# A change to a kernel

A Trainium2 kernel in raw Bass. Each change is traced through the code before it is run; then its result is given, and at the end why.

## The inputs

From the reference program:

~~~python
kernel_name = 'mk_flamingo_gated_d1_seqx_r8_75d11d'
~~~

The reference program's inputs, by name, type and shape:

~~~text
x: float32 [4, 512, 128]
ctx_1024: float32 [4, 77, 128]
mask_BxS2_bk0: bool [4, 77]
g_xattn: float32 [1]
g_ffn: float32 [1]
L0_xattn_W_Q: float32 [128, 128]
L0_xattn_b_Q: float32 [128]
L0_xattn_W_K: float32 [128, 128]
L0_xattn_b_K: float32 [128]
L0_xattn_W_V: float32 [128, 128]
L0_xattn_b_V: float32 [128]
L0_xattn_W_O: float32 [128, 128]
L0_xattn_b_O: float32 [128]
L0_ffn_Wr: float32 [128, 8]
L0_ffn_Wg: float32 [8, 128, 64]
L0_ffn_Wu: float32 [8, 128, 64]
L0_ffn_Wd: float32 [8, 64, 128]
L0_ffn_Sg: float32 [128, 128]
L0_ffn_Su: float32 [128, 128]
L0_ffn_Sd: float32 [128, 128]
L0_ffn_expert_bias: float32 [8]
~~~

## The kernel

This version passes the check below. Parts that the changes do not touch are left out, as marked.

~~~python
from contextlib import ExitStack
import concourse.bass as bass
from concourse import mybir
F32 = mybir.dt.float32
F32R = mybir.dt.float32r
U8 = mybir.dt.uint8
ALU = mybir.AluOpType
ACT = mybir.ActivationFunctionType
AX = mybir.AxisListType
P = 128
B = 4
S = 512
D = 128
NT = S // P
H = 16
DH = D // H
LK = 77
G = 4
HG = H // G
GR = HG * DH
TERMS = 3
KR = TERMS * GR
MR = 2 * HG
GK = HG * LK
HALF = 2 * GK
NC = 5
CH = 2 * NC
GS = 436
E = 8
FE = 64
EC = E * FE // P
FC = EC + 1
EPS = 1e-5
QB = 3
PR = 4
HR = 4
LAG = 2
CHUNKS = CH * B
FFN = FC * B
MAXIMA = G * NT
MAX_RUNS = [(MAXIMA // 2, 0, [3, 3, 2]), (0, 3, [3, 3, 3, 3, 2, 2]), (0, 10, [3, 3, 2, 2, 2, 2, 2]), (0, 20, [3, 3, 2, 2, 2, 2, 2])]
def chunk_rows(c):
    return min(P, HALF - P * c)
def kx_parts(half, c):
    parts = []
    if P * c < GK:
        parts.append((2 * half, 2 * half * GS + P * c))
    if P * c + chunk_rows(c) > GK:
        parts.append((2 * half + 1, 2 * half * GS + P + P * c))
    return parts
STEP = {
    "ln1_stats": [None, None, 0, 7], "ln1_apply": [None, None, 1, 9],
    "t1": [None, None, 2, 12], "xnt": [None, None, 2, 12], "q": [None, None, 3, 13],
    "qh": [None, None, 3, 13], "ql": [None, None, 4, 14],
    "k": [None, None, 4, 14], "kx": [None, 1, 5, 15], "v": [None, 3, 6, 16], "vr": [0, 4, 7, 17],
    "split_max": [2, 8, 16, 26], "mt": [3, 8, 17, 27],
    "inverse0": [7, 17, 27, 37], "normalise0": [8, 18, 28, 38], "inverse1": [12, 22, 32, None], "normalise1": [13, 23, 33, 42],
    "project": [14, 24, 34, 44], "residual": [15, 25, 35, 45], "ln2": [17, 27, 37, 46], "t2": [18, 28, 38, 47],
    "x2h": [18, 28, 38, 47], "x2l": [19, 29, 39, 47], "logits": [20, 30, 40, 48], "sum": [21, 31, 41, 48], "pick": [21, 31, 44, 49],
    "weights": [24, 34, 47, 52], "rt": [26, 36, 49, 54],
    "indicator": [8, 18],
    "wo": [1], "bo": [3], "bias": [4],
}
KX_BESIDE = [None, 4, 1, 1]
def due(stage, step):
    return [b for b, at in enumerate(STEP[stage]) if at == step]
def max_due(step):
    pairs = []
    for b, (before, start, run) in enumerate(MAX_RUNS):
        if start <= step < start + len(run):
            done = before + sum(run[:step - start])
            pairs += [(b, n) for n in range(done, done + run[step - start])]
    return pairs
def repeats_due(step):
    return [(b, i) for b in range(B) for i in range(3) if STEP["vr"][b] is not None and STEP["vr"][b] + i == step]
def drain_order():
    order = [("k", 0)] + [("mx", 0, n) for n in range(MAXIMA // 2)] + [("first_mt",), ("k", 1), ("v", 0)]
    for step in range(CHUNKS + FFN):
        if step >= CHUNKS:
            order.append(("up", step - CHUNKS))
        order += [("mx", b, n) for b, n in max_due(step)]
        for stage in ("mt", "k", "v"):
            order += [(stage, b) for b in due(stage, step)]
        order += [("vr", b, i) for b, i in repeats_due(step)]
        order += [("rt", b) for b in due("rt", step)]
    return order
DRAIN = {use: n for n, use in enumerate(drain_order())}
CHUNK_ORDER = [FC - 1] + list(range(EC))
def build(nc, x, ctx, mask, mask_t, g_att, g_ffn, w_q, b_q, b_qx, w_k, b_k, w_v, b_v, w_o, b_o,
          w_r, w_g, w_u, w_d, s_g, s_u, s_d, e_bias, out):
    with ExitStack() as stack:
        def sb(name, shape, dt=F32):
            return stack.enter_context(nc.sbuf_tensor(name, shape, dt))
        def ps(name):
            return stack.enter_context(nc.psum_tensor(name, [P, 512], F32))
        def sem(name):
            return stack.enter_context(nc.semaphore(name))
        X = sb("X", [P, B, NT, D])
        XR = sb("XR", [P, B, NT, D])
        CTX = sb("CTX", [LK, B, D])
        MASK8 = sb("MASK8", [LK, B, LK], U8); MASKT = sb("MASKT", [LK, B], U8)
        WQ = sb("WQ", [D, D]); WK = sb("WK", [D, D]); WV = sb("WV", [D, D]); WO = sb("WO", [D, D])
        BQ = sb("BQ", [D, 1]); BV = sb("BV", [D, 1]); BO = sb("BO", [P, D])
        BK = sb("BK", [KR, G]); BQX = sb("BQX", [KR, G])
        GATES = sb("GATES", [P, 2]); TG = sb("TG", [P, 2])
        WR = sb("WR", [D, E]); EB = sb("EB", [P, E])
        WGU = sb("WGU", [D, 2, FC * P])
        WD = sb("WD", [P, FC, D])
        ID = sb("ID", [P, P])
        NEG_HALF = sb("NEG_HALF", [P, NT]); EULER = sb("EULER", [P, NT])
        RANK = sb("RANK", [P, E])
        WKX = sb("WKX", [D, G, TERMS, GR])
        WOG = sb("WOG", [D, D])
        BVB = sb("BVB", [D, P])
        BIAS = sb("BIAS", [P, D])
        SEL = sb("SEL", [LK, 3, LK], F32R)
        BD = sb("BD", [P, NC, H // 2, DH])
        MK = sb("MK", [KR, HG])
        MI = sb("MI", [P, HG])
        MIH = sb("MIH", [H, H // 2])
        SELE0 = sb("SELE0", [2 * E, E])
        SELE = sb("SELE", [2 * E, E, FE], F32R)
        WGUH = sb("WGUH", [D, 2, FC * P], F32R); WGUL = sb("WGUL", [D, 2, FC * P], F32R)
        WRX = sb("WRX", [D, 2, E], F32R)
        WDG = sb("WDG", [P, FC, D])
        INV = sb("INV", [LK, B, LK]); RV = sb("RV", [LK, B])
        NV = sb("NV", [LK, B]); NV1 = sb("NV1", [LK, B]); RNV = sb("RNV", [LK, B])
        VC = sb("VC", [LK, B]); ALLM = sb("ALLM", [LK, B]); VE = sb("VE", [LK, B])
        AI = sb("AI", [LK, B, 2, LK])
        CT = sb("CT", [D, B, 2, LK])
        ST1 = sb("ST1", [P, B, NT, 6]); MV1 = sb("MV1", [P, B, NT, 2])
        VE1 = sb("VE1", [P, B, NT]); RS1 = sb("RS1", [P, B, NT])
        XN = sb("XN", [P, 2, NT, D]); XNT = sb("XNT", [D, 2, S])
        QH = sb("QH", [D, 2, S], F32R); QL = sb("QL", [D, 2, S], F32R)
        QX = sb("QX", [KR + MR, QB, G, S], F32R)
        KF = sb("KF", [KR, 2, G, LK]); KS = sb("KS", [KR, 2, G, LK], F32R)
        KX = sb("KX", [KR + MR, QB, G * GS], F32R)
        VF = sb("VF", [LK, 2, 2, D // 2])
        VRH = sb("VRH", [LK, 2, 4, D // 2], F32R); VRL = sb("VRL", [LK, 2, 2, D // 2], F32R)
        VBD = sb("VBD", [P, QB, NC, 2, P])
        MX = sb("MX", [P, B, NT, H])
        MHL = sb("MHL", [P, B, NT, G, 2, HG], F32R)
        MT = sb("MT", [2 * H, 2, S], F32R)
        PROB = sb("PROB", [P, PR, S])
        LD = sb("LD", [P, S]); RD = sb("RD", [P, S])
        AT = sb("AT", [D, S])
# ... lines 147 to 150 left out
        WQX = PROB[:, 0, 0:TERMS * D].rearrange("p (g j r) -> p g j r", g=G, j=TERMS)
        LG = sb("LG", [P, B, NT, E]); LG2 = sb("LG2", [P, B, NT, E])
        EQ = sb("EQ", [P, B, 2, NT, E]); CA = sb("CA", [P, B, 2, NT, E]); OH = sb("OH", [P, B, 2, NT, E])
        M12 = sb("M12", [P, B, 2, NT]); RK = sb("RK", [P, B, 2, NT])
        DM = sb("DM", [P, B, NT]); EX = sb("EX", [P, B, NT]); SM = sb("SM", [P, B, NT])
        W1 = sb("W1", [P, B, NT]); W2 = sb("W2", [P, B, NT])
        RA = sb("RA", [P, B, NT, E]); RB = sb("RB", [P, B, NT, E]); RW = sb("RW", [P, B, NT, E])
        RHL = sb("RHL", [P, B, NT, 2, E], F32R)
        RWT = sb("RWT", [2 * E, B, S], F32R)
        MT0, IND = RWT[:, B - 2:B], X2L[0:H].rearrange("p b s -> p (b s)")[:, S:S + HALF]
        AR = sb("AR", [P, 2, S])
        SL, HID, OUT = XNT, PROB, XN
# ... lines 163 to 172 left out
        d_q = [sem(f"d_q{b}") for b in range(B)]
# ... lines 174 to 180 left out
        prep = sem("prep")
        var1_ready = sem("var1_ready"); xn_ready = sem("xn_ready"); ql_ready = sem("ql_ready")
        ct_ready = sem("ct_ready"); ks_ready = sem("ks_ready"); vr_ready = sem("vr_ready")
        vbd_ready = sem("vbd_ready"); mhl_ready = sem("mhl_ready");
# ... lines 185 to 189 left out
        ar_ready = sem("ar_ready"); out_ready = sem("out_ready")
        wqx_ready = sem("wqx_ready"); q0h_ready = sem("q0h_ready"); q0l_ready = sem("q0l_ready")
        ct_done = sem("ct_done"); q0_done = sem("q0_done")
        tanh_ready = sem("tanh_ready"); ind_ready = sem("ind_ready")
        xnt_ready = sem("xnt_ready"); qh_ready = sem("qh_ready"); kx_ready = sem("kx_ready")
        exp_ready = sem("exp_ready"); ln_ready = sem("ln_ready"); rd_ready = sem("rd_ready")
        x2h_ready = sem("x2h_ready"); silu_ready = sem("silu_ready")
# ... lines 197 to 200 left out
        gate_done = sem("gate_done"); rw_done = sem("rw_done"); y_chunk = sem("y_chunk"); y_done = sem("y_done")
        PREP_MK, PREP_MI, PREP_MIH, PREP_SELE0, PREP_SEL, PREP_SELE, PREP_AI, PREP_AI2, PREP_WO, PREP_BVB = range(1, 11)
        CONST_ID, CONST_PAD, CONST_BD, CONST_RANK = 1, 2, 4, 5
        Q0_BANK = [sring[0], sring[1], acc[0], acc[1]]
        block = stack.enter_context(nc.Block())
        def tok(ap, b):
            return ap.rearrange("b (p t) d -> b p t d", t=NT)[b]
        def col(ap):
            return ap.rearrange("(p o) -> p o", o=1)
        def on_all(ap, n):
            return ap.rearrange("(o k) -> o k", o=1).to_broadcast([n, ap.shape[0]])
        @block.sync
        def _(sp):
            sp.dma_start(X[:, 0], tok(x, 0)).then_inc(d_x[0], 16)
            sp.dma_start(MASK8[:], mask.rearrange("(o b) k -> o b k", o=1).to_broadcast([LK, B, LK])).then_inc(d_mask, 16)
            sp.dma_start(MASKT[:], mask_t).then_inc(d_mask, 16)
            sp.dma_start(CTX[:], ctx.rearrange("b k d -> k b d")).then_inc(d_ctx, 16)
            sp.dma_start(X[:, 1], tok(x, 1)).then_inc(d_x[1], 16)
            sp.dma_start(WV[:], w_v).then_inc(d_wv, 16)
            sp.dma_start(BQ[:], col(b_q)).then_inc(d_bq1, 16)
            sp.dma_start(X[:, 2], tok(x, 2)).then_inc(d_x[2], 16)
            sp.dma_start(X[:, 3], tok(x, 3)).then_inc(d_x[3], 16)
            def send_q(b):
                if b >= QB:
                    sp.wait_ge(s_done, CH * (b - QB + 1))
                sp.wait_ge(qh_ready, b)
                sp.wait_ge(ql_ready, b)
                for g in range(G):
                    rows = slice(GR * g, GR * g + GR)
                    for term, src in enumerate((QH, QH, QL)):
                        sp.dma_start(QX[GR * term:GR * term + GR, b % QB, g, :].bitcast(F32),
                                     src[rows, b % 2, :].bitcast(F32)).then_inc(d_q[b], 16)
            def send_max(b):
                if b >= QB:
                    sp.wait_ge(s_done, CH * (b - QB + 1))
                sp.wait_ge(drained, DRAIN[("mt", b)] + 1)
                for g in range(G):
                    sp.dma_start(QX[KR:KR + MR, b % QB, g, :].bitcast(F32),
                                 MT[MR * g:MR * g + MR, b % 2, :].bitcast(F32)).then_inc(d_m[b], 16)
            sp.dma_start(WGU[:, 0, 0:EC * P].rearrange("d (e f) -> d e f", e=E), w_g.rearrange("e d f -> d e f")).then_inc(d_ffn, 16)
            sp.dma_start(WGU[:, 1, 0:EC * P].rearrange("d (e f) -> d e f", e=E), w_u.rearrange("e d f -> d e f")).then_inc(d_ffn, 16)
            sp.dma_start(WGU[:, 0, EC * P:], s_g).then_inc(d_ffn, 16)
            sp.dma_start(WGU[:, 1, EC * P:], s_u).then_inc(d_ffn, 16)
            sp.dma_start(WD[:, 0:EC, :], w_d.rearrange("(c e) f d -> (e f) c d", c=EC)).then_inc(d_ffn, 16)
            sp.dma_start(WD[:, EC, :], s_d).then_inc(d_ffn, 16)
            sp.dma_start(WR[:], w_r).then_inc(d_ffn, 16)
            send_q(1)
            for now in range(CHUNKS):
                for b in due("q", now):
                    send_q(b)
                for b in due("mt", now):
                    if b > 0:
                        send_max(b)
            for b in range(B):
                sp.wait_ge(out_ready, b + 1)
                sp.dma_start(tok(out, b), OUT[:, b % 2]).then_inc(d_out[b], 16)
            for b in range(B):
                sp.wait_ge(d_out[b], 16)
        @block.gpsimd
        def _(pool):
            steps = [0]
            def step(ins):
                steps[0] += 1
                ins.then_inc(pool_step, 1)
                pool.wait_ge(pool_step, steps[0])
# ... lines 266 to 269 left out
            step(pool.memset(EULER[:], 2.718281828459045))
            for term in range(TERMS):
                pool.dma_start(BK[GR * term:GR * term + GR, :], b_k).then_inc(d_bk, 16)
            def rstd(mv, ve, rs, b, ready):
                step(pool.tensor_scalar(ve[:, b], mv[:, b, :, 1], EPS, None, ALU.add))
                pool.tensor_tensor(rs[:, b], ve[:, b], NEG_HALF[:], ALU.pow).then_inc(ready, 1)
# ... lines 276 to 297 left out
            def residual_bias(b):
                pool.wait_ge(d_x[b], 16)
                pool.wait_ge(bias_ready, 1)
                pool.tensor_tensor(XR[:, b], X[:, b], BIAS[:].unsqueeze(1).to_broadcast([P, NT, D]), ALU.add).then_inc(xb_ready, 1)
# ... lines 302 to 325 left out
        def _(act):
# ... lines 327 to 329 left out
            for term in range(TERMS):
                act.dma_start(BQX[GR * term:GR * term + GR, :], b_qx).then_inc(d_bq, 16)
            def repeated(wx, w):
                return act.activation(wx, w[:].rearrange("p (g r) -> p g r", g=G).unsqueeze(2).to_broadcast([D, G, TERMS, GR]), ACT.Copy)
# ... lines 334 to 336 left out
            repeated(WKX[:], WK).then_inc(wqx_ready, 1)
            def xnt(b):
                act.wait_ge(t1_done, b + 1)
                if b == 2:
                    act.wait_ge(q0_done, G)
                if b == 3:
                    act.wait_ge(q_done, 1)
                act.activation(XNT[:, b % 2], pre[:], ACT.Copy).then_inc(xnt_ready, 1)
            def qh(b):
                act.wait_ge(q_done, b)
                if b >= 3:
                    act.wait_ge(d_q[b - 2], 16 * TERMS * G)
                act.activation(QH[:, b % 2], pre[:], ACT.Identity, bias=BQ[:]).then_inc(qh_ready, 1)
            def first_context(pair):
                act.wait_ge(ct_done, pair + 1)
                act.activation(CT[:, 2 * pair:2 * pair + 2].rearrange("p b a k -> p (b a k)"), post[:, 0:4 * LK], ACT.Copy).then_inc(ct_ready, 1)
            def first_queries(g):
                act.wait_ge(q0_done, g + 1)
                act.activation(QX[0:KR, 0, g], Q0_BANK[g][0:KR, :], ACT.Identity, bias=BQX[:, g:g + 1]).then_inc(q0h_ready, 1)
            def indicator(s):
                act.activation(KX[KR:KR + MR, s].rearrange("p (g c) -> p g c", g=G)[:, :, 0:GK]
                               .rearrange("p g (h k) -> p g h k", h=HG),
                               MI[KR:KR + MR, :].unsqueeze(1).unsqueeze(3).to_broadcast([MR, G, HG, LK]),
                               ACT.Copy).then_inc(ind_ready, 1)
            def kx(b, heads=range(HG)):
                act.wait_ge(ks_ready, b + 1)
                if b >= QB:
                    act.wait_ge(s_done, CH * (b - QB + 1))
                for h in heads:
                    act.activation(KX[0:KR, b % QB].rearrange("p (g c) -> p g c", g=G)[:, :, LK * h:LK * h + LK],
                                   KS[:, b % 2].bitcast(F32), ACT.Copy, scale=MK[:, h:h + 1]).then_inc(kx_ready, 1)
            def exp(n):
                rows = chunk_rows(n % NC)
                act.wait_ge(s_done, n + 1)
                if n >= PR:
                    act.wait_ge(pv_done, n - PR + 1)
                act.activation(PROB[0:rows, n % PR], sring[n % 2][0:rows, :], ACT.Exp, scale=DH ** -0.5).then_inc(exp_ready, 1)
            def inverse(b, half):
                n = 2 * b + half
                num, den = (slice(0, 64), slice(64, P)) if half == 0 else (slice(64, P), slice(0, 64))
                act.wait_ge(pv_done, NC * (n + 1))
                act.activation(LD[num], acc[n % 2][den, :], ACT.Ln).then_inc(ln_ready, 1)
                act.wait_ge(ln_ready, n + 1)
                if n >= 2:
                    act.wait_ge(at_ready, n - 1)
                act.activation(RD[num], LD[num], ACT.Exp, scale=-1.0).then_inc(rd_ready, 1)
            def x2h(b):
                act.wait_ge(t2_done, b + 1)
                act.activation(X2H[:, b], post[:], ACT.Copy).then_inc(x2h_ready, 1)
            xnt(0)
            act.wait_ge(d_bq, 48)
            first_queries(0)
            first_context(0)
            first_queries(1)
            kx(0)
            first_queries(2)
            first_queries(3)
            xnt(1)
            act.wait_ge(d_bq1, 16)
            qh(1)
            act.wait_ge(prep, PREP_MIH)
            act.activation(IND.rearrange("p (h k) -> p h k", k=LK), MIH[:].unsqueeze(2).to_broadcast([H, H // 2, LK]), ACT.Copy).then_inc(ind_ready, 1)
            indicator(1)
            first_context(1)
            act.wait_ge(d_gate, 32)
            act.activation(TG[:], GATES[:], ACT.Tanh).then_inc(tanh_ready, 1)
            nc.scalar.preload_act_table_set("natural_log_exp_and_others")
            def silu(n):
                act.wait_ge(gate_done, n + 1)
                if n >= 2:
                    act.wait_ge(drained, DRAIN[("up", n - 2)] + 1)
                act.activation(SL[:, n % 2], sring[n % 2][:], ACT.Silu).then_inc(silu_ready, 1)
            for now in range(CHUNKS + FFN):
                if now < CHUNKS:
                    exp(now)
                else:
                    silu(now - CHUNKS)
                for half in range(2):
                    for b in due(f"inverse{half}", now):
                        inverse(b, half)
                for b in due("xnt", now):
                    xnt(b)
                for b in due("qh", now):
                    qh(b)
                for b in range(1, B):
                    if 0 <= now - STEP["kx"][b] < HG // KX_BESIDE[b]:
                        first = KX_BESIDE[b] * (now - STEP["kx"][b])
                        kx(b, range(first, first + KX_BESIDE[b]))
# ... lines 425 to 429 left out
        def _(v):
            steps = [0]
            def step(ins):
                steps[0] += 1
                ins.then_inc(dve, 1)
                v.wait_ge(dve, steps[0])
            def mark(ins):
                steps[0] += 1
                ins.then_inc(dve, 1)
                return steps[0]
            def stats(src, st, mv, b, ready):
                for t in range(NT):
                    m = mark(v.bn_stats(st[:, b, t], src[:, b, t]))
                v.wait_ge(dve, m)
                for t in range(NT):
                    last = v.bn_aggr(mv[:, b, t], st[:, b, t])
                    if t < NT - 1:
                        mark(last)
                last.then_inc(ready, 1)
            def ln1_stats(b):
                v.wait_ge(d_x[b], 16)
                stats(X, ST1, MV1, b, var1_ready)
            def ln1_apply(b):
                v.wait_ge(rs1_ready, b + 1)
                if b >= 2:
                    v.wait_ge(t1_done, b - 1)
                for t in range(NT):
                    v.tensor_scalar(XN[:, b % 2, t], X[:, b, t], MV1[:, b, t, 0:1], RS1[:, b, t:t + 1],
                                    ALU.subtract, ALU.mult).then_inc(xn_ready, 1)
            def ql(b):
                v.wait_ge(q_done, b)
                v.wait_ge(qh_ready, b)
                if b >= 3:
                    v.wait_ge(d_q[b - 2], 16 * TERMS * G)
                v.scalar_tensor_tensor(QL[:, b % 2], pre[:], BQ[:], QH[:, b % 2].bitcast(F32), ALU.add, ALU.subtract).then_inc(ql_ready, 1)
            def first_queries(g):
                lo = slice(2 * GR, KR)
                v.wait_ge(q0h_ready, g + 1)
                v.scalar_tensor_tensor(QX[lo, 0, g], Q0_BANK[g][lo, :], BQX[lo, g:g + 1], QX[lo, 0, g].bitcast(F32),
                                       ALU.add, ALU.subtract).then_inc(q0l_ready, 1)
            def full(use):
                v.wait_ge(filled, DRAIN[use] + 1)
                return dring[DRAIN[use] % 2]
            def keys_k(b):
                bank = full(("k", b))
                v.tensor_tensor(KF[:, b % 2], bank[0:KR, 0:GK].rearrange("p (g k) -> p g k", g=G),
                                BK[:].unsqueeze(2).to_broadcast([KR, G, LK]), ALU.add).then_inc(drained, 1)
                v.wait_ge(drained, DRAIN[("k", b)] + 1)
                if b >= 2:
                    v.wait_ge(kx_ready, HG * (b - 1))
                step(v.tensor_copy(KS[:, b % 2], KF[:, b % 2]))
                lo = slice(GR, 2 * GR)
                v.tensor_tensor(KS[lo, b % 2], KF[lo, b % 2], KS[lo, b % 2].bitcast(F32), ALU.subtract).then_inc(ks_ready, 1)
            def keys_v(b):
                bank = full(("v", b))
                v.tensor_scalar(VF[:, b % 2], bank[0:LK, 0:D].rearrange("p (a c) -> p a c", a=2), VE[:, b:b + 1], None, ALU.mult).then_inc(drained, 1)
                v.wait_ge(drained, DRAIN[("v", b)] + 1)
                if b >= 2:
                    v.wait_ge(filled, DRAIN[("vr", b - 2, 2)] + 1)
                mark(v.tensor_copy(VRH[:, b % 2, 0:4:3], VF[:, b % 2]))
                step(v.tensor_copy(VRH[:, b % 2, 1:3], VE[:, b:b + 1].unsqueeze(2).to_broadcast([LK, 2, D // 2])))
                v.tensor_tensor(VRL[:, b % 2], VF[:, b % 2], VRH[:, b % 2, 0:4:3].bitcast(F32), ALU.subtract).then_inc(vr_ready, 1)
            def keys_vr(b, i):
# ... lines 493 to 496 left out
                v.tensor_tensor(VBD[:, b % QB, first:last].rearrange("p c a (t n) -> p c (a t) n", t=2),
                                bank[:, 0:(last - first) * 2 * P].rearrange("p (c q n) -> p c q n", q=4, n=P // 2),
                                BD[:, first:last].rearrange("p c h d -> p c (h d)").unsqueeze(2).to_broadcast([P, last - first, 4, P // 2]),
                                ALU.mult).then_inc(drained, 1)
            def maximum(b, n):
                bank = full(("mx", b, n))
                g, t = n // NT, n % NT
                v.tensor_reduce(MX[:, b, t, HG * g:HG * g + HG], bank[:, 0:GK].rearrange("p (h k) -> p h k", k=LK), AX.X, ALU.max).then_inc(drained, 1)
            def split_max(b):
                v.wait_ge(drained, DRAIN[("mx", b, MAXIMA - 1)] + 1)
                mx = MX[:, b].rearrange("p t (g r) -> p (t g) r", g=G)
                hl = MHL[:, b].rearrange("p t g m r -> p (t g) m r")
                step(v.tensor_scalar(hl[:, :, 0, :], mx, -1.0, None, ALU.mult))
                v.scalar_tensor_tensor(hl[:, :, 1, :], mx, -1.0, hl[:, :, 0, :].bitcast(F32), ALU.mult, ALU.subtract).then_inc(mhl_ready, 1)
            def split_first_max(half):
                v.wait_ge(drained, DRAIN[("mx", 0, MAXIMA // 2 * (half + 1) - 1)] + 1)
                groups = range(G // 2 * half, G // 2 * (half + 1))
                for g in groups:
                    m = mark(v.tensor_scalar(MHL[:, 0, :, g, 0], MX[:, 0, :, HG * g:HG * g + HG], -1.0, None, ALU.mult))
                v.wait_ge(dve, m)
                for g in groups:
                    v.scalar_tensor_tensor(MHL[:, 0, :, g, 1], MX[:, 0, :, HG * g:HG * g + HG], -1.0, MHL[:, 0, :, g, 0].bitcast(F32),
                                           ALU.mult, ALU.subtract).then_inc(mhl_ready, 1)
            def first_max_rows(half):
                bank = full(("mt", 0) if half else ("first_mt",))
                v.tensor_copy(MT0[:, half], bank[0:H, :]).then_inc(drained, 1)
            def max_rows(b):
                bank = full(("mt", b))
                if b == 3:
                    v.wait_ge(d_m[1], 16 * G)
                v.tensor_copy(MT[:, b % 2], bank[0:2 * H, :]).then_inc(drained, 1)
            def normalise(b, half):
                n = 2 * b + half
                num, den = (slice(0, 64), slice(64, P)) if half == 0 else (slice(64, P), slice(0, 64))
                if n < 2 * B - 1:
                    v.wait_ge(rd_ready, n + 1)
                else:
                    v.wait_ge(pv_done, NC * (n + 1))
                    v.wait_ge(at_ready, n - 1)
                    step(v.reciprocal(RD[num], acc[n % 2][den, :]))
                if b >= 1:
                    v.wait_ge(o_done, b)
                v.tensor_tensor(AT[num], acc[n % 2][num, :], RD[num], ALU.mult).then_inc(at_ready, 1)
            def residual(b):
                v.wait_ge(o_done, b + 1)
                v.wait_ge(xb_ready, b + 1)
                v.tensor_tensor(XR[:, b].rearrange("p t d -> p (t d)"), post[:], XR[:, b].rearrange("p t d -> p (t d)"), ALU.add).then_inc(x1_ready, 1)
                v.wait_ge(x1_ready, b + 1)
                stats(XR, ST2, MV2, b, var2_ready)
            def ln2_apply(b):
                v.wait_ge(rs2_ready, b + 1)
                if b >= 1:
                    v.wait_ge(t2_done, b)
                for t in range(NT):
                    v.tensor_scalar(XN2[:, t], XR[:, b, t], MV2[:, b, t, 0:1], RS2[:, b, t:t + 1],
                                    ALU.subtract, ALU.mult).then_inc(xn2_ready, 1)
            def x2l(b):
                v.wait_ge(x2h_ready, b + 1)
                v.tensor_tensor(X2L[:, b], post[:], X2H[:, b].bitcast(F32), ALU.subtract).then_inc(x2l_ready, 1)
            def over_experts(a):
                return a.unsqueeze(2).to_broadcast([P, NT, E])
            def over_tiles(a):
                return a.unsqueeze(1).to_broadcast([P, NT, E])
            def pick(b, k, logits):
                step(v.tensor_reduce(M12[:, b, k], logits, AX.X, ALU.max))
                step(v.tensor_tensor(EQ[:, b, k], logits, over_experts(M12[:, b, k]), ALU.is_equal))
                step(v.tensor_tensor(CA[:, b, k], EQ[:, b, k], over_tiles(RANK[:]), ALU.mult))
                step(v.tensor_reduce(RK[:, b, k], CA[:, b, k], AX.X, ALU.max))
                step(v.tensor_tensor(OH[:, b, k], over_tiles(RANK[:]), over_experts(RK[:, b, k]), ALU.is_equal))
            def logit_sum(b):
                v.wait_ge(lg_done, b + 1)
                v.tensor_reduce(LG2[:, b], post[:, 0:NT * 2 * E].rearrange("p (t m e) -> p t e m", t=NT, m=2), AX.X, ALU.add).then_inc(lg_ready, 1)
            def route_pick(b):
                v.wait_ge(lg_ready, b + 1)
                v.wait_ge(const_ready, CONST_RANK)
                step(v.tensor_tensor(LG[:, b], LG2[:, b], over_tiles(EB[:]), ALU.add))
                pick(b, 0, LG[:, b])
                step(v.scalar_tensor_tensor(LG2[:, b], OH[:, b, 0], -3.0e38, LG[:, b], ALU.mult, ALU.add))
                pick(b, 1, LG2[:, b])
                v.tensor_tensor(DM[:, b], M12[:, b, 1], M12[:, b, 0], ALU.subtract).then_inc(dm_ready, 1)
            def route_weights(b):
                v.wait_ge(ex_ready, b + 1)
                step(v.tensor_scalar(SM[:, b], EX[:, b], 1.0, None, ALU.add))
                step(v.reciprocal(W1[:, b], SM[:, b]))
                step(v.tensor_tensor(W2[:, b], EX[:, b], W1[:, b], ALU.mult))
                mark(v.tensor_tensor(RA[:, b], OH[:, b, 0], over_experts(W1[:, b]), ALU.mult))
                step(v.tensor_tensor(RB[:, b], OH[:, b, 1], over_experts(W2[:, b]), ALU.mult))
                step(v.tensor_tensor(RW[:, b], RA[:, b], RB[:, b], ALU.add))
                step(v.tensor_copy(RHL[:, b, :, 0], RW[:, b]))
                v.tensor_tensor(RHL[:, b, :, 1], RW[:, b], RHL[:, b, :, 0].bitcast(F32), ALU.subtract).then_inc(rhl_ready, 1)
            def finish_rows(b):
                v.wait_ge(y_done, b + 1)
                if b >= 2:
                    v.wait_ge(d_out[b - 2], 16)
                bank = y_bank[b % 2]
                v.tensor_tensor(OUT[:, b % 2].rearrange("p t d -> p (t d)"), bank[:], XR[:, b].rearrange("p t d -> p (t d)"), ALU.add).then_inc(out_ready, 1)
            v.wait_ge(const_ready, CONST_ID)
            v.tensor_reduce(MK[:], ID[0:KR, 0:KR].rearrange("p (j h d) -> p h j d", j=TERMS, h=HG), AX.XY, ALU.add).then_inc(prep, 1)
            v.tensor_reduce(MI[KR:KR + MR], ID[KR:KR + MR, KR:KR + MR].rearrange("p (j h) -> p h j", h=HG), AX.X, ALU.add).then_inc(prep, 1)
            v.tensor_reduce(MIH[:].rearrange("p (g h) -> p g h", h=HG), ID[0:H, 0:H].rearrange("p (g j h) -> p g h j", h=HG, j=2), AX.X, ALU.add).then_inc(prep, 1)
            v.tensor_reduce(SELE0[:], ID[0:2 * E, 0:2 * E].rearrange("p (j e) -> p e j", j=2), AX.X, ALU.add).then_inc(prep, 1)
            v.tensor_copy(SEL[:], ID[0:LK, 0:LK].unsqueeze(1).to_broadcast([LK, 3, LK])).then_inc(prep, 1)
            v.wait_ge(prep, PREP_SELE0)
            v.tensor_copy(SELE[:], SELE0[:].unsqueeze(2).to_broadcast([2 * E, E, FE])).then_inc(prep, 1)
            ln1_stats(0)
            v.wait_ge(d_mask, 32)
# ... lines 603 to 613 left out
            def mixing(b0, b1):
                for b in range(b0, b1):
                    mark_a = mark(v.scalar_tensor_tensor(AI[:, b, 0], ID[0:LK, 0:LK], VC[:, b:b + 1], ID[0:LK, 0:LK], ALU.mult, ALU.mult))
                v.wait_ge(dve, mark_a)
                for b in range(b0, b1):
                    last = v.scalar_tensor_tensor(AI[:, b, 0], INV[:, b], RV[:, b:b + 1], AI[:, b, 0], ALU.mult, ALU.add)
                    if b < b1 - 1:
                        mark(last)
                last.then_inc(prep, 1)
            mixing(0, 2)
            ln1_stats(1)
            mixing(2, B)
            mark(v.tensor_tensor(VE[:], VC[:], ALLM[:], ALU.add))
            first_queries(0)
            ln1_apply(1)
            v.wait_ge(d_bk, 48)
            keys_k(0)
            first_queries(1)
            for n in range(MAXIMA // 2):
                maximum(0, n)
            split_first_max(0)
            first_queries(2)
            first_max_rows(0)
            first_queries(3)
            keys_k(1)
            keys_v(0)
            ql(1)
            v.wait_ge(const_ready, CONST_BD)
            def hidden(n):
                c, b = CHUNK_ORDER[n % FC], n // FC
                bank = full(("up", n))
                if n < HR:
                    v.wait_ge(pv_done, CHUNKS - HR + n + 1)
                elif (n - HR) % FC < FC - 1:
                    v.wait_ge(y_chunk, (n - HR) - (n - HR) // FC + 1)
                else:
                    v.wait_ge(y_done, (n - HR) // FC + 1)
                v.wait_ge(silu_ready, n + 1)
                if c == FC - 1:
                    v.tensor_tensor(HID[:, n % HR], SL[:, n % 2], bank[:], ALU.mult).then_inc(drained, 1)
                else:
                    v.wait_ge(rw_done, EC * b + c + 1)
                    v.tensor_tensor(AR[:, n % 2], SL[:, n % 2], rw_bank[:], ALU.mult).then_inc(ar_ready, 1)
                    v.wait_ge(ar_ready, EC * b + c + 1)
                    v.tensor_tensor(HID[:, n % HR], AR[:, n % 2], bank[:], ALU.mult).then_inc(drained, 1)
            for now in range(CHUNKS + FFN):
                if now >= CHUNKS:
                    hidden(now - CHUNKS)
                for half in range(2):
                    for b in due(f"normalise{half}", now):
                        normalise(b, half)
                for b, n in max_due(now):
                    maximum(b, n)
                for b in due("split_max", now):
                    if b == 0:
                        split_first_max(1)
                    else:
                        split_max(b)
                for b in due("ql", now):
                    ql(b)
                for _ in due("wo", now):
                    v.wait_ge(tanh_ready, 1)
                    v.wait_ge(d_att, 64)
                    v.tensor_scalar(WOG[:], WO[:], TG[:, 0:1], None, ALU.mult).then_inc(prep, 1)
                    v.tensor_copy(BVB[:], BV[:].to_broadcast([D, P])).then_inc(prep, 1)
                for _ in due("bias", now):
                    v.wait_ge(bo_done, 1)
                    v.scalar_tensor_tensor(BIAS[:], BO[:], TG[:, 0:1], post[:, 0:D], ALU.mult, ALU.add).then_inc(bias_ready, 1)
                for b in due("mt", now):
                    if b == 0:
                        first_max_rows(1)
                    else:
                        max_rows(b)
                for b in due("k", now):
# ... lines 688 to 698 left out
                for b in due("ln1_stats", now):
                    ln1_stats(b)
                for b in due("ln1_apply", now):
                    ln1_apply(b)
                for b in due("sum", now):
                    logit_sum(b)
                for b in due("pick", now):
                    route_pick(b)
                for b in due("weights", now):
                    route_weights(b)
                for b in due("rt", now):
                    v.tensor_copy(RWT[:, b], full(("rt", b))[0:2 * E, :]).then_inc(drained, 1)
                if now > CHUNKS + FC and (now - CHUNKS) % FC == LAG:
                    finish_rows((now - CHUNKS) // FC - 1)
            finish_rows(B - 1)
        @block.tensor
        def _(pe):
            def drained_bank(use):
                n = DRAIN[use]
                if n >= 2:
                    pe.wait_ge(drained, n - 1)
                return dring[n % 2]
            def t1(b):
                pe.wait_ge(xn_ready, NT * (b + 1))
                if b == 1:
                    pe.wait_ge(xnt_ready, 1)
                if b >= 2:
                    pe.wait_ge(qh_ready, b - 1)
                    pe.wait_ge(ql_ready, b - 1)
                for t in range(NT):
                    last = pe.transpose(pre[:, P * t:P * t + P], XN[:, b % 2, t], ID[:])
                last.then_inc(t1_done, 1)
            def q(b):
                pe.wait_ge(xnt_ready, b + 1)
                pe.matmul(pre[:], WQ[:], XNT[:, b % 2], start=True, stop=True).then_inc(q_done, 1)
            def context(pair):
                if pair > 0:
                    pe.wait_ge(ct_ready, pair)
                for b in (2 * pair, 2 * pair + 1):
                    at = 2 * LK * (b - 2 * pair)
                    last = pe.matmul(post[:, at:at + 2 * LK], CTX[:, b], AI[:, b].rearrange("p a k -> p (a k)"), start=True, stop=True)
                last.then_inc(ct_done, 1)
            def first_queries(g):
                pe.matmul(Q0_BANK[g][0:KR, :], WQX[:, g].rearrange("p j r -> p (j r)"), XNT[:, 0], start=True, stop=True).then_inc(q0_done, 1)
            def keys_k(b):
                bank = drained_bank(("k", b))
                pe.wait_ge(ct_ready, b // 2 + 1)
                for g in range(G):
                    last = pe.matmul(bank[0:KR, LK * g:LK * g + LK], WKX[:, g].rearrange("p a r -> p (a r)"), CT[:, b, 0],
                                     start=True, stop=True)
                last.then_inc(filled, 1)
            def keys_v(b):
                bank = drained_bank(("v", b))
                pe.matmul(bank[0:LK, 0:D], CT[:, b, 1], WV[:], start=True, stop=True).then_inc(filled, 1)
            def keys_vr(b, i):
                bank = drained_bank(("vr", b, i))
                pe.wait_ge(vr_ready, b + 1)
                sel = SEL[:].rearrange("p a k -> p (a k)")
                for c in range(2 * i, min(2 * i + 2, NC)):
                    at = P * c % LK
                    both = bank[:, 2 * P * (c - 2 * i):2 * P * (c - 2 * i + 1)]
                    pe.matmul(both, sel[:, at:at + P], VRH[:, b % 2].rearrange("p a n -> p (a n)"), start=True, stop=False)
                    last = pe.matmul(both.rearrange("p (q n) -> p q n", q=4)[:, 0:4:3], sel[:, at:at + P], VRL[:, b % 2],
                                     start=False, stop=True)
                last.then_inc(filled, 1)
            def maximum(b, n):
                bank = drained_bank(("mx", b, n))
                g, t = n // NT, n % NT
                pe.matmul(bank[:, 0:GK], QX[0:KR, b % QB, g, P * t:P * t + P], KX[0:KR, b % QB, GS * g:GS * g + GK],
                          start=True, stop=True).then_inc(filled, 1)
            def first_max_rows(half):
                bank = drained_bank(("mt", 0) if half else ("first_mt",))
                pe.wait_ge(mhl_ready, G // 2 * (half + 1))
                for t in range(NT):
                    rows = MHL[:, 0, t, G // 2 * half:G // 2 * (half + 1)].rearrange("p g m r -> p (g m r)")
                    last = pe.transpose(bank[0:H, P * t:P * t + P], rows.bitcast(F32), ID[:])
                last.then_inc(filled, 1)
            def max_rows(b):
                bank = drained_bank(("mt", b))
                pe.wait_ge(mhl_ready, G + b)
                for t in range(NT):
                    last = pe.transpose(bank[0:2 * H, P * t:P * t + P], MHL[:, b, t].rearrange("p g m r -> p (g m r)").bitcast(F32), ID[:])
                last.then_inc(filled, 1)
            def scores(n):
                b, i = n // CH, n % CH
                half, c = i // NC, i % NC
                rows = chunk_rows(c)
                if n >= 2:
                    pe.wait_ge(exp_ready, n - 1)
                parts = kx_parts(half, c)
                depth = KR if b == 0 else KR + MR
                for k, (g, at) in enumerate(parts):
                    last = pe.matmul(sring[n % 2][0:rows, :], KX[0:depth, b % QB, at:at + rows], QX[0:depth, b % QB, g],
                                     start=(k == 0), stop=(b > 0 and k == len(parts) - 1))
                if b == 0:
                    if c == 0:
                        pe.wait_ge(drained, DRAIN[("mt", 0) if half else ("first_mt",)] + 1)
                    last = pe.matmul(sring[n % 2][0:rows, :], IND[:, P * c:P * c + rows], MT0[:, half], start=False, stop=True)
                last.then_inc(s_done, 1)
            def weigh(n):
                b, i = n // CH, n % CH
                half, c = i // NC, i % NC
                rows = chunk_rows(c)
                if c == 0 and 2 * b + half >= 2:
                    pe.wait_ge(at_ready, 2 * b + half - 1)
                pe.wait_ge(exp_ready, n + 1)
                last = pe.matmul(acc[(2 * b + half) % 2][:], VBD[0:rows, b % QB, c, half], PROB[0:rows, n % PR],
                                 start=(c == 0), stop=(c == NC - 1))
                last.then_inc(pv_done, 1)
            def project(b):
                pe.wait_ge(at_ready, 2 * b + 2)
                pe.wait_ge(*((lg_ready, b) if b >= 1 else (bias_ready, 1)))
                for t in range(NT):
                    last = pe.matmul(post[:, D * t:D * t + D], AT[:, P * t:P * t + P], WOG[:], start=True, stop=True)
                last.then_inc(o_done, 1)
            def t2(b):
                pe.wait_ge(xn2_ready, NT * (b + 1))
                for t in range(NT):
                    last = pe.transpose(post[:, P * t:P * t + P], XN2[:, t], ID[:])
                last.then_inc(t2_done, 1)
# ... lines 819 to 828 left out
            def routing_rows(b):
                pe.wait_ge(rhl_ready, b + 1)
                bank = drained_bank(("rt", b))
                for t in range(NT):
                    last = pe.transpose(bank[0:2 * E, P * t:P * t + P], RHL[:, b, t].rearrange("p m e -> p (m e)").bitcast(F32), ID[:])
                last.then_inc(filled, 1)
            def split_product(bank, w, c, b, done):
                at = slice(P * c, P * c + P)
                for k, (wt, xt) in enumerate(((WGUH, X2H), (WGUH, X2L), (WGUL, X2H))):
                    last = pe.matmul(bank[:], wt[:, w, at], xt[:, b], start=(k == 0), stop=(k == 2))
                last.then_inc(done, 1)
            def gate_up(n):
                b, c = n // FC, CHUNK_ORDER[n % FC]
                if n < 2:
                    pe.wait_ge(exp_ready, CH * B - 1 + n)
                else:
                    pe.wait_ge(silu_ready, n - 1)
                split_product(sring[n % 2], 0, c, b, gate_done)
                split_product(drained_bank(("up", n)), 1, c, b, filled)
                if c < EC:
                    m = EC * b + c
                    if m >= 1:
                        pe.wait_ge(ar_ready, m)
                    else:
                        pe.wait_ge(at_ready, 2 * B - 1)
                    pe.wait_ge(drained, DRAIN[("rt", b)] + 1)
                    pe.matmul(rw_bank[:], SELE[:, 2 * c:2 * c + 2].rearrange("p e f -> p (e f)"), RWT[:, b], start=True, stop=True).then_inc(rw_done, 1)
            def down(n):
                b, k = n // FC, n % FC
                c = CHUNK_ORDER[k]
                bank = y_bank[b % 2]
                pe.wait_ge(drained, DRAIN[("up", n)] + 1)
                if k == 0 and b == 0:
                    pe.wait_ge(wffn_ready, 5)
                if k == 0 and b == 1:
                    pe.wait_ge(at_ready, 2 * B)
                if k == 0 and b >= 2:
                    pe.wait_ge(out_ready, b - 1)
                for t in range(NT):
                    last = pe.matmul(bank[:, D * t:D * t + D], HID[:, n % HR, P * t:P * t + P], WDG[:, c],
                                     start=(k == 0 and t == 0), stop=(k == FC - 1 and t == NT - 1), skip_group_check=True)
                last.then_inc(y_done if k == FC - 1 else y_chunk, 1)
            pe.wait_ge(const_ready, CONST_ID)
            t1(0)
            pe.wait_ge(wqx_ready, 1)
            pe.wait_ge(xnt_ready, 1)
            first_queries(0)
            pe.wait_ge(d_ctx, 16)
            pe.wait_ge(prep, PREP_AI)
            context(0)
            first_queries(1)
            pe.wait_ge(wqx_ready, 2)
            keys_k(0)
            first_queries(2)
            first_queries(3)
            t1(1)
            pe.wait_ge(kx_ready, HG)
            for n in range(MAXIMA // 2):
                if n % NT == 0:
                    pe.wait_ge(q0l_ready, n // NT + 1)
                maximum(0, n)
                if n == NT:
                    pe.wait_ge(prep, PREP_AI2)
                    context(1)
                    q(1)
            first_max_rows(0)
            keys_k(1)
            pe.wait_ge(d_wv, 16)
            keys_v(0)
            pe.wait_ge(const_ready, CONST_PAD)
            for now in range(CHUNKS + FFN + LAG):
                if now < CHUNKS:
                    if now % CH == 0:
                        pe.wait_ge(ind_ready, now // CH + 1)
                        if now > 0:
                            pe.wait_ge(d_m[now // CH], 16 * G)
                    scores(now)
                elif now < CHUNKS + FFN:
                    if now == CHUNKS:
                        pe.wait_ge(wffn_ready, 4)
                    gate_up(now - CHUNKS)
                for b, n in max_due(now):
                    if b == 0 and n % NT == 0:
                        pe.wait_ge(q0l_ready, n // NT + 1)
                    if b > 0 and n == 0:
                        pe.wait_ge(kx_ready, HG * (b + 1))
                        pe.wait_ge(d_q[b], 16 * TERMS * G)
                    maximum(b, n)
                for b in due("t1", now):
                    t1(b)
                for b in due("q", now):
                    q(b)
                for _ in due("bo", now):
                    pe.wait_ge(prep, PREP_BVB)
                    pe.wait_ge(ct_ready, 2)
                    pe.matmul(post[:, 0:D], BVB[:], WOG[:], start=True, stop=True).then_inc(bo_done, 1)
                for b in due("project", now):
                    project(b)
                for b in due("t2", now):
                    t2(b)
                for b in due("mt", now):
                    if b == 0:
                        first_max_rows(1)
                    else:
                        max_rows(b)
                for b in due("k", now):
                    keys_k(b)
                for b in due("v", now):
                    keys_v(b)
                for b in due("logits", now):
                    logits(b)
                for b, i in repeats_due(now):
                    keys_vr(b, i)
                for b in due("rt", now):
                    routing_rows(b)
                if LAG <= now < CHUNKS + LAG:
                    weigh(now - LAG)
                elif now >= CHUNKS + LAG:
                    down(now - CHUNKS - LAG)
def kernel(**inputs):
    import numpy as np
    import concourse.bacc as bacc
    from concourse.bass_utils import run_bass_kernel_spmd
    names = ["x", "ctx_1024", "mask_BxS2_bk0", "g_xattn", "g_ffn",
             "L0_xattn_W_Q", "L0_xattn_b_Q", "L0_xattn_W_K", "L0_xattn_b_K", "L0_xattn_W_V", "L0_xattn_b_V",
             "L0_xattn_W_O", "L0_xattn_b_O", "L0_ffn_Wr", "L0_ffn_Wg", "L0_ffn_Wu", "L0_ffn_Wd",
             "L0_ffn_Sg", "L0_ffn_Su", "L0_ffn_Sd", "L0_ffn_expert_bias"]
    nc = bacc.Bacc("TRN2", target_bir_lowering=False, num_devices=1)
    arrays, args = {}, []
    for name in names:
        a = np.ascontiguousarray(inputs[name])
        if name == "L0_xattn_b_K":
            a = np.ascontiguousarray(a.reshape(G, GR).T)
        views = [a]
        if name == "mask_BxS2_bk0":
            views.append(np.ascontiguousarray(a.T))
        if name == "L0_xattn_b_Q":
            views.append(np.ascontiguousarray(a.reshape(G, GR).T))
        for i, a in enumerate(views):
            arrays[f"in{i}_{name}"] = a
            args.append(nc.dram_tensor(f"in{i}_{name}", a.shape, mybir.dt.from_np(a.dtype), kind="ExternalInput").ap())
    result = nc.dram_tensor("out_0", (B, S, D), F32, kind="ExternalOutput").ap()
    build(nc, *args, result)
    return run_bass_kernel_spmd(nc, [arrays], core_ids=[0]).results[0]["out_0"]
~~~

## The check

Each version is built for the chip and then run in the instruction-level simulator with its race detector on. The run must end, and the outputs must be finite and agree with the reference within bounds. A version can fail by a data race, a semaphore race, a deadlock, NaN or inf, wrong values, a read of memory that it has not written, or a refusal by the build. The simulator fills memory that was never written with NaN and refuses most reads of bytes that still belong to an earlier tile.

## Change 1, to the kernel above

~~~diff
--- before.py
+++ after.py
@@ -38,7 +38,7 @@
 CHUNKS = CH * B
 FFN = FC * B
 MAXIMA = G * NT
-MAX_RUNS = [(MAXIMA // 2, 0, [3, 3, 2]), (0, 3, [3, 3, 3, 3, 2, 2]), (0, 10, [3, 3, 2, 2, 2, 2, 2]), (0, 20, [3, 3, 2, 2, 2, 2, 2])]
+MAX_RUNS = [(MAXIMA // 2, 0, [3, 3, 2]), (0, 3, [3, 3, 4, 3, 3]), (0, 10, [3, 3, 2, 2, 2, 2, 2]), (0, 20, [3, 3, 2, 2, 2, 2, 2])]
 def chunk_rows(c):
     return min(P, HALF - P * c)
 def kx_parts(half, c):
@@ -53,7 +53,7 @@
     "t1": [None, None, 2, 12], "xnt": [None, None, 2, 12], "q": [None, None, 3, 13],
     "qh": [None, None, 3, 13], "ql": [None, None, 4, 14],
     "k": [None, None, 4, 14], "kx": [None, 1, 5, 15], "v": [None, 3, 6, 16], "vr": [0, 4, 7, 17],
-    "split_max": [2, 8, 16, 26], "mt": [3, 8, 17, 27],
+    "split_max": [3, 8, 17, 27], "mt": [3, 8, 17, 27],
     "inverse0": [7, 17, 27, 37], "normalise0": [8, 18, 28, 38], "inverse1": [12, 22, 32, None], "normalise1": [13, 23, 33, 42],
     "project": [14, 24, 34, 44], "residual": [15, 25, 35, 45], "ln2": [17, 27, 37, 46], "t2": [18, 28, 38, 47],
     "x2h": [18, 28, 38, 47], "x2l": [19, 29, 39, 47], "logits": [20, 30, 40, 48], "sum": [21, 31, 41, 48], "pick": [21, 31, 44, 49],
@@ -70,7 +70,7 @@
         if start <= step < start + len(run):
             done = before + sum(run[:step - start])
             pairs += [(b, n) for n in range(done, done + run[step - start])]
-    return pairs
+    return pairs[:(len(pairs) + 1) // 2], pairs[(len(pairs) + 1) // 2:]
 def repeats_due(step):
     return [(b, i) for b in range(B) for i in range(3) if STEP["vr"][b] is not None and STEP["vr"][b] + i == step]
 def drain_order():
@@ -78,11 +78,13 @@
     for step in range(CHUNKS + FFN):
         if step >= CHUNKS:
             order.append(("up", step - CHUNKS))
-        order += [("mx", b, n) for b, n in max_due(step)]
+        early, late = max_due(step)
+        order += [("mx", b, n) for b, n in early]
         for stage in ("mt", "k", "v"):
             order += [(stage, b) for b in due(stage, step)]
         order += [("vr", b, i) for b, i in repeats_due(step)]
         order += [("rt", b) for b in due("rt", step)]
+        order += [("mx", b, n) for b, n in late]
     return order
 DRAIN = {use: n for n, use in enumerate(drain_order())}
 CHUNK_ORDER = [FC - 1] + list(range(EC))
@@ -224,10 +226,11 @@
                 if b >= QB:
                     sp.wait_ge(s_done, CH * (b - QB + 1))
                 sp.wait_ge(qh_ready, b)
-                sp.wait_ge(ql_ready, b)
-                for g in range(G):
-                    rows = slice(GR * g, GR * g + GR)
-                    for term, src in enumerate((QH, QH, QL)):
+                for term, src in enumerate((QH, QH, QL)):
+                    if src is QL:
+                        sp.wait_ge(ql_ready, b)
+                    for g in range(G):
+                        rows = slice(GR * g, GR * g + GR)
                         sp.dma_start(QX[GR * term:GR * term + GR, b % QB, g, :].bitcast(F32),
                                      src[rows, b % 2, :].bitcast(F32)).then_inc(d_q[b], 16)
             def send_max(b):
@@ -388,12 +391,12 @@
             first_queries(0)
             first_context(0)
             first_queries(1)
+            xnt(1)
             kx(0)
+            act.wait_ge(d_bq1, 16)
+            qh(1)
             first_queries(2)
             first_queries(3)
-            xnt(1)
-            act.wait_ge(d_bq1, 16)
-            qh(1)
             act.wait_ge(prep, PREP_MIH)
             act.activation(IND.rearrange("p (h k) -> p h k", k=LK), MIH[:].unsqueeze(2).to_broadcast([H, H // 2, LK]), ACT.Copy).then_inc(ind_ready, 1)
             indicator(1)
@@ -631,13 +634,14 @@
             first_queries(1)
             for n in range(MAXIMA // 2):
                 maximum(0, n)
+                if n == 1:
+                    ql(1)
             split_first_max(0)
             first_queries(2)
             first_max_rows(0)
             first_queries(3)
             keys_k(1)
             keys_v(0)
-            ql(1)
             v.wait_ge(const_ready, CONST_BD)
             def hidden(n):
                 c, b = CHUNK_ORDER[n % FC], n // FC
@@ -662,7 +666,8 @@
                 for half in range(2):
                     for b in due(f"normalise{half}", now):
                         normalise(b, half)
-                for b, n in max_due(now):
+                early, late = max_due(now)
+                for b, n in early:
                     maximum(b, n)
                 for b in due("split_max", now):
                     if b == 0:
@@ -708,6 +713,8 @@
                     route_weights(b)
                 for b in due("rt", now):
                     v.tensor_copy(RWT[:, b], full(("rt", b))[0:2 * E, :]).then_inc(drained, 1)
+                for b, n in late:
+                    maximum(b, n)
                 if now > CHUNKS + FC and (now - CHUNKS) % FC == LAG:
                     finish_rows((now - CHUNKS) // FC - 1)
             finish_rows(B - 1)
@@ -764,6 +771,11 @@
             def maximum(b, n):
                 bank = drained_bank(("mx", b, n))
                 g, t = n // NT, n % NT
+                if b == 0 and t == 0:
+                    pe.wait_ge(q0l_ready, g + 1)
+                if b > 0 and n == 0:
+                    pe.wait_ge(kx_ready, HG * (b + 1))
+                    pe.wait_ge(d_q[b], 16 * TERMS * G)
                 pe.matmul(bank[:, 0:GK], QX[0:KR, b % QB, g, P * t:P * t + P], KX[0:KR, b % QB, GS * g:GS * g + GK],
                           start=True, stop=True).then_inc(filled, 1)
             def first_max_rows(half):
@@ -879,18 +891,15 @@
             first_queries(1)
             pe.wait_ge(wqx_ready, 2)
             keys_k(0)
+            t1(1)
             first_queries(2)
+            q(1)
             first_queries(3)
-            t1(1)
             pe.wait_ge(kx_ready, HG)
             for n in range(MAXIMA // 2):
-                if n % NT == 0:
-                    pe.wait_ge(q0l_ready, n // NT + 1)
                 maximum(0, n)
-                if n == NT:
-                    pe.wait_ge(prep, PREP_AI2)
-                    context(1)
-                    q(1)
+            pe.wait_ge(prep, PREP_AI2)
+            context(1)
             first_max_rows(0)
             keys_k(1)
             pe.wait_ge(d_wv, 16)
@@ -907,12 +916,8 @@
                     if now == CHUNKS:
                         pe.wait_ge(wffn_ready, 4)
                     gate_up(now - CHUNKS)
-                for b, n in max_due(now):
-                    if b == 0 and n % NT == 0:
-                        pe.wait_ge(q0l_ready, n // NT + 1)
-                    if b > 0 and n == 0:
-                        pe.wait_ge(kx_ready, HG * (b + 1))
-                        pe.wait_ge(d_q[b], 16 * TERMS * G)
+                early, late = max_due(now) if now < CHUNKS else ([], [])
+                for b, n in early:
                     maximum(b, n)
                 for b in due("t1", now):
                     t1(b)
@@ -945,6 +950,8 @@
                     weigh(now - LAG)
                 elif now >= CHUNKS + LAG:
                     down(now - CHUNKS - LAG)
+                for b, n in late:
+                    maximum(b, n)
 def kernel(**inputs):
     import numpy as np
     import concourse.bacc as bacc
~~~

### Trace

1. The diff in order.
- `MAX_RUNS[1]` becomes `[3,3,4,3,3]` (steps 3 to 7). `split_max` becomes `[3, 8, 17, 27]`.
- `max_due` returns an early and a late half. `drain_order` puts the late half after `rt`, which renumbers `DRAIN` and the parity of `dring`.
- `send_q` sends both QH terms before waiting on `ql_ready`; it touches QX and `d_q`.
- Act: `xnt(1)` precedes `kx(0)`, and `qh(1)` precedes `first_queries(2)`; they touch XNT, `pre` and QH.
- Vector: `ql(1)` runs after `maximum(0,1)`. The loop has early maxima first and late ones after `rt`.
- Tensor: `maximum` carries the q0l, kx and d_q waits. The prologue moves `t1(1)`, `q(1)` and `context(1)`. Late maxima follow `weigh`.

2. Maxima counts. Batch 0 has 8+3+3+2 = 16. Batch 1 has 3+3+4+3+3 = 16. Batches 2 and 3 have 3+3+2*5 = 16. Batch 0 ends late in step 2, batch 1 in step 7, batch 2 in step 16, batch 3 in step 26. The splits at 3, 8, 17 and 27 each come one step later. `split_max` waits on `DRAIN[("mx", b, MAXIMA - 1)] + 1`, which the vector queue has already supplied. An old split at step 2 would have waited on its own later work; the table edit removes that.

3. Do the three orders agree?
- `drain_order`: up, early, mt, k, v, vr, rt, late.
- Tensor: gate_up, early, mt, k, v, vr, rt, weigh, late.
- Vector: hidden, early, split, mt, k..., rt, late. The v and vr calls sit in left-out lines, between mt and rt.
- Prologue: k0=0, mx0..7=1..8, first_mt=9, k1=10, v0=11, in the same order on both engines.
- Step 0: early 12,13; vr(0,0)=14; late 15. Step 1: 16,17; vr(0,1)=18; 19. Step 2: 20; vr(0,2)=21; 22. Step 3: 23,24; mt0=25; v1=26; 27.
- `pe.wait_ge(drained, n - 1)` means use n-2 has been drained, so each bank is free before it is refilled. From step 40 on there are no maxima, so the tensor side's empty lists agree.

4. `weigh` has no wait on VBD. Is VBD still written before it is read? `weigh(0)` in step 2 needs vr(0,0), `drained` >= 15. The tensor queue has just passed vr(0,2), use 21, with `drained` >= 20. `weigh(2)` in step 4 needs 19, and step 3's uses already demanded more. `weigh(4)` in step 6 needs 22, also exceeded. Batch 1's repeats end in step 6 and its first weigh is step 12, after the maxima uses of steps 10 and 11. Batch 2 has 9 against 22, batch 3 has 19 against 32. The internals of `keys_vr` are partly left out and unchanged.

5. Tensor prologue, run by hand.
- `t1(1)` waits for `xn_ready` 8 and `xnt_ready` 1. Vector supplies the first from `ln1_apply(1)`, before its `keys_k(0)`, so there is no cycle.
- Act then does `xnt(1)` on `t1_done` 2. `q(1)` waits for `xnt_ready` 2, so `pre` has been read before it is overwritten, and XNT slot 1 is complete.
- `kx(0)` needs `ks_ready` 1, from vector `keys_k(0)`, whose fill precedes `t1(1)` on the tensor queue.
- `qh(1)` needs `q_done` 1, issued after tensor `first_queries(2)`, which waits on nothing. `first_queries(3)` comes after `q(1)`, and `q(1)` needs only `xnt(1)`. Act's later `q0_done` waits of 3 and 4 are met.

6. Can `ql(1)` between maxima block vector? It needs `q_done` 1 and `qh_ready` 1. Tensor ran `q(1)` before any maximum, and `qh(1)` needs only act's `kx(0)` and the bias load. Tensor's maximum 4 needs `q0l_ready` 2, which vector gave before maximum 0. Reading `pre` is safe: the next writer is `t1(2)`, which waits for `qh_ready` 1 and `ql_ready` 1. Vector reads `pre` only after act finished, so those reads do not share the bank in time.

7. `context(1)` after eight maxima: it waits for PREP_AI2 and, through `ct_ready` 1, for the first copy out of `post`. Act's `first_context(1)` waits for `ct_done` 2; act owes nothing to those maxima after `qh(1)`. `bo` still waits for `ct_ready` 2.

8. The q0 banks alias `sring` and `acc`. `scores(0)` and `scores(1)` overwrite groups 0 and 1; maximum 4 has waited for `q0l_ready` 2. `weigh(0)` overwrites `acc[0]`; maximum 8 in step 0 waits for 3. Maximum 12, early in step 1, waits for 4, well before `weigh(5)` uses `acc[1]` and `scores(5)` to `scores(9)` read groups 2 and 3. WQX shares PROB slot 0: `exp(0)` follows act's wait on `q0_done` 4.

9. `send_q`: does sending QH early expose a slot? For batch 3 the `s_done` 10 wait still comes first; batch 0's maxima precede `scores(9)` on the tensor queue, whose MATMULs complete in program order. QH reads are ordered after `qh_ready`, and QL reads after `ql_ready`. The rewrite by `qh(3)` and `ql(3)` waits for `d_q[1]` at 192, all 12 transfers. The only waits on `d_q` are full totals, so mixed partial increments cannot satisfy them. Maximum `(b,0)` is always early and carries the kx and d_q waits.

10. Same-step split and mt. In step 27 tensor's `max_rows(3)` waits for `mhl_ready` 7. Vector first does `normalise(2,0)`, needing `inverse(2,0)`, which needs `pv_done` 25 from `weigh(24)` in step 26, and `exp(27)` needing `scores(27)` at the head of the tensor step. `o_done` 2 comes from step 24. All lie earlier on the tensor queue. In step 17 no normalise is due. In step 3 vector's early maxima need batch 1's QX and kx, whose producers (SP's first `send_q`, act step 1) do not wait for step 3; `scores(5)` needs mt0 two steps later.

11. Do late maxima behind `weigh` close a loop? `weigh(10)` in step 12 needs `at_ready` 1 (vector step 8), `weigh(15)` in 17 needs 2 (step 13), `weigh(20)` in 22 needs 3 (step 18). `weigh` also needs `exp(now-2)`, whose score is already issued. Vector's step-s late maxima come after those. The `rt` steps 26 and 36 need weights from 24 and 34. No cycle shows.

12. Weighing. The riskiest access is `weigh(0)` reading VBD under the renumbered drains; it is closed by `pe.wait_ge(drained, n - 1)` for use 21. Next is `q(1)` over `pre`, closed by `pe.wait_ge(xnt_ready, b + 1)`. The arithmetic is unchanged and no operand is new. The forecast is a pass; what remains open is only the left-out code, such as `logits` and aliases of QH.

Verdict before the run: it passes the check (chance of passing: 88 in 100).

### Result

The version passed the check.

## Why change 1 passed

A near version deadlocked:

~~~text
DeadlockException: Deadlock detected!
simulate(): machine quiescent with 20 timeline(s) still parked — deadlock:
  core 0 I-1463: parked on SemWait { wait: SyncWait { sync_type: semaphore, id: 145, ant_name: Some("drained"), wait_mode: sem_ge_imm, wait_value: Some(22), wait_reg: None }, receive_overhead_ns: 12 }
  core 0 I-201: parked on SemWait { wait: SyncWait { sync_type: semaphore, id: 136, ant_name: Some("var1_ready"), wait_mode: sem_ge_imm, wait_value: Some(4), wait_reg: None }, receive_overhead_ns: 35 }
[cut]
~~~

From that version to this one:

~~~diff
--- before.py
+++ after.py
@@ -39,5 +39,5 @@
 FFN = FC * B
 MAXIMA = G * NT
-MAX_RUNS = [(MAXIMA // 2, 0, [3, 3, 2]), (0, 3, [3, 3, 3, 3, 2, 2]), (0, 10, [3, 3, 2, 2, 2, 2, 2]), (0, 20, [3, 3, 2, 2, 2, 2, 2])]
+MAX_RUNS = [(MAXIMA // 2, 0, [3, 3, 2]), (0, 3, [3, 3, 4, 3, 3]), (0, 10, [3, 3, 2, 2, 2, 2, 2]), (0, 20, [3, 3, 2, 2, 2, 2, 2])]
 def chunk_rows(c):
     return min(P, HALF - P * c)
@@ -54,5 +54,5 @@
     "qh": [None, None, 3, 13], "ql": [None, None, 4, 14],
     "k": [None, None, 4, 14], "kx": [None, 1, 5, 15], "v": [None, 3, 6, 16], "vr": [0, 4, 7, 17],
-    "split_max": [2, 8, 16, 26], "mt": [3, 8, 17, 27],
+    "split_max": [3, 8, 17, 27], "mt": [3, 8, 17, 27],
     "inverse0": [7, 17, 27, 37], "normalise0": [8, 18, 28, 38], "inverse1": [12, 22, 32, None], "normalise1": [13, 23, 33, 42],
     "project": [14, 24, 34, 44], "residual": [15, 25, 35, 45], "ln2": [17, 27, 37, 46], "t2": [18, 28, 38, 47],
~~~

The weakest point is vector order within one step: `split_max` is reached before the late maxima. `split_first_max(1)` waits on `DRAIN[("mx", 0, MAXIMA // 2 * (half + 1) - 1)] + 1`. Batch 0's last maximum is late in step 2. Step 2's uses are 20 (early maximum), 21 (`vr`), 22 (late maximum), so that wait asks for 23.

The near version had `"split_max": [2, 8, 16, 26]`. In step 2 its vector queue would wait for 23 with only uses 0 to 20 drained, a count of 21; uses 21 and 22 lie behind that wait on the same queue. The message shows `drained` parked at 22. That is likely the tensor queue's `pe.wait_ge(drained, n - 1)` for use 23, `maximum(1, 0)`; the vector wait itself is likely in the cut part. `var1_ready` at 4 fits too, since `ln1_stats(3)` is due only in step 7.

`[3, 8, 17, 27]` puts each split one step after its last maximum. Batch 1 needs the other edit: the old run ended in step 8, with its last maximum late, beside the split at 8. `[3, 3, 4, 3, 3]` ends in step 7. That second block was not run separately. The deciding rule comes from the code: an in-order queue must not wait for an increment that its own later instruction gives.

On a chip. No chip run of this version is shown, and a pass in the simulator leaves that open.

The trace in hindsight. The forecast was right, and step 2 decided it: it counted each batch's last maximum and said that "An old split at step 2 would have waited on its own later work". The near version's deadlock bears this out.

Step 10 is false in "Vector first does `normalise(2,0)`" for step 27: the table has `"normalise0": [8, 18, 28, 38]`, so it is due in 28, and step 27 has only `inverse(2, 0)` on the scalar queue. The step with both a normalise and a split is 8: `normalise(0, 0)` needs `pv_done` 5, from `weigh(4)` in step 6, so it closes.

Step 4 rests partly on `keys_vr`, partly left out. The pass settles for the simulator the doubts about `logits` and aliases of QH left open in step 12.

To carry over. When part of a stage's work moves to the end of a step, check that every wait for its last item comes after that item on the same in-order queue, for each batch's own last step; here both the run lengths and the split steps had to change.
